# A change to a kernel

A Trainium2 kernel in Tile for eight cores. Each change is traced through the code before it is run; then its result is given, and at the end why.

## The inputs

From the reference program:

~~~python
kernel_name = 'mk_decoder_postln_d1_seqx_r2_0cd444'
~~~

The reference program's inputs, by name, type and shape, before any split over the cores:

~~~text
x: bfloat16 [8, 512, 512]
ctx_1024: bfloat16 [8, 512, 512]
L0_attn_W: bfloat16 [512, 1536]
L0_xattn_Wq: bfloat16 [512, 1024]
L0_xattn_bq: bfloat16 [1024]
L0_xattn_Wk: bfloat16 [512, 1024]
L0_xattn_bk: bfloat16 [1024]
L0_xattn_Wv: bfloat16 [512, 1024]
L0_xattn_bv: bfloat16 [1024]
L0_xattn_Wo: bfloat16 [1024, 512]
L0_xattn_bo: bfloat16 [512]
L0_ffn_cond: bfloat16 [4, 2048, 256]
L0_ffn_mask: bfloat16 [4, 2048]
L0_ffn_W_shared: bfloat16 [512, 512]
L0_ffn_W_expert: bfloat16 [512, 512]
L0_ffn_W_gate: bfloat16 [512, 7]
L0_ffn_bias: bfloat16 [512]
~~~

## The kernel

This version passes the check below.

~~~python
import contextlib
import numpy as np
import concourse.bass as bass
import concourse.tile as tile
from concourse import mybir
from concourse.libnrt import PhysicalAddress, get_dma_mask_from_physical, logical_to_physical_core_id
BF = mybir.dt.bfloat16
F32 = mybir.dt.float32
AF = mybir.ActivationFunctionType
ALU = mybir.AluOpType
PSUM = bass.MemoryType.PSUM
ET = mybir.EngineType
S = 512
D = 512
H = 16
DK = 64
NT = 4
E1 = 7
PIECES = (1, 1, 2, 4)
RLO = 1e-30
RHI = 1e25
SC1 = float(1.0 / np.sqrt(512.0))
SC2 = float(1.0 / np.sqrt(8.0))
def input_shard_spec():
    return {
        "x": (("core_a", "core_b", "hbm"), None, None),
        "ctx_1024": (("core_a", "core_b", "hbm"), None, None),
    }
def kernel(tc, ins, outs):
    nc = tc.nc
    out = outs[0]
    x_d, ctx_d = ins["x"], ins["ctx_1024"]
    nc.scalar.preload_act_table_set("natural_log_exp_and_others")
    with (
        tc.tile_pool(name="cst", bufs=1) as cst,
        tc.tile_pool(name="wk", bufs=2) as wk,
        tc.tile_pool(name="sm", bufs=4) as sm,
        tc.tile_pool(name="ps", bufs=2, space=PSUM) as ps,
        tc.manual_schedule(engines={ET.PE}),
        contextlib.ExitStack() as es_,
    ):
        xT = cst.tile([128, 4, S], BF, name="xT")
        cT = cst.tile([128, 4, S], BF, name="cT")
        xs = cst.tile([128, NT, D], BF, name="xs")
        wqkv = cst.tile([128, 4, 3 * D], BF, name="wqkv")
        wq = cst.tile([128, 4, H * DK], BF, name="wq")
        wk_ = cst.tile([128, 4, H * DK], BF, name="wk_")
        wv = cst.tile([128, 4, H * DK], BF, name="wv")
        wo = cst.tile([128, 8, D], BF, name="wo")
        wshT = cst.tile([128, 4, D], BF, name="wshT")
        wexT = cst.tile([128, 4, D], BF, name="wexT")
        wg = cst.tile([128, 4, E1], BF, name="wg")
        bqk = cst.tile([16, 128], BF, name="bqk")
        bv = cst.tile([128, H * DK], BF, name="bv")
        bo = cst.tile([128, D], BF, name="bo")
        bf_ = cst.tile([128, D], BF, name="bf_")
        def rows(t):
            return t.rearrange("(a p) f -> p a f", p=128)
        wr = rows(ins["L0_attn_W"][:, :])
        nc.sync.dma_start_transpose(out=xT[:], in_=x_d[0])
        for c in (0, 2):
            nc.scalar.dma_start(out=wqkv[:, c:c + 2, D:2 * D], in_=wr[:, c:c + 2, D:2 * D])
        nc.scalar.dma_start(out=wqkv[:, :, 0:D], in_=wr[:, :, 0:D])
        nc.sync.dma_start(out=wqkv[:, :, 2 * D:], in_=wr[:, :, 2 * D:])
        nc.sync.dma_start_transpose(out=cT[:], in_=ctx_d[0])
        nc.gpsimd.dma_start(out=bqk[0:8, :], in_=ins["L0_xattn_bq"][:].rearrange("(a p) -> a p", p=128))
        nc.gpsimd.dma_start(out=bqk[8:16, :], in_=ins["L0_xattn_bk"][:].rearrange("(a p) -> a p", p=128))
        nc.sync.dma_start(out=wk_[:], in_=rows(ins["L0_xattn_Wk"][:, :]))
        nc.sync.dma_start(out=xs[:], in_=rows(x_d[0]))
        nc.sync.dma_start(out=wv[:], in_=rows(ins["L0_xattn_Wv"][:, :]))
        nc.sync.dma_start(out=bv[:], in_=ins["L0_xattn_bv"][:].unsqueeze(0).to_broadcast([128, H * DK]))
        nc.sync.dma_start(out=bo[:], in_=ins["L0_xattn_bo"][:].unsqueeze(0).to_broadcast([128, D]))
        nc.sync.dma_start(out=wq[:], in_=rows(ins["L0_xattn_Wq"][:, :]))
        nc.sync.dma_start(out=wo[:], in_=rows(ins["L0_xattn_Wo"][:, :]))
        nc.sync.dma_start_transpose(out=wshT[:], in_=ins["L0_ffn_W_shared"][:, :])
        nc.sync.dma_start_transpose(out=wexT[:], in_=ins["L0_ffn_W_expert"][:, :])
        nc.sync.dma_start(out=wg[:], in_=rows(ins["L0_ffn_W_gate"][:, :]))
        nc.sync.dma_start(out=bf_[:], in_=ins["L0_ffn_bias"][:].unsqueeze(0).to_broadcast([128, D]))
        warm = cst.tile([128, 512], BF, name="warm")
        nc.vector.memset(warm[:], 0.0)
        identf = cst.tile([128, 128], F32, name="identf")
        ident = cst.tile([128, 128], BF, name="ident")
        nc.gpsimd.memset(identf[:], 1.0)
        nc.gpsimd.affine_select(
            out=identf[:], in_=identf[:], compare_op=ALU.is_equal, fill=0.0,
            base=0, pattern=[[-1, 128]], channel_multiplier=1,
        )
        nc.vector.tensor_copy(ident[:], identf[:])
        ones = cst.tile([128, 1], BF, name="ones")
        nc.vector.memset(ones[:], 1.0)
        onesr = cst.tile([1, 128], BF, name="onesr")
        nc.vector.memset(onesr[:], 1.0)
        eps = cst.tile([128, 1], F32, name="eps")
        nc.vector.memset(eps[:], 1e-5)
        mhalf = cst.tile([128, 1], F32, name="mhalf")
        nc.vector.memset(mhalf[:], -0.5)
        V = cst.tile([128, NT, H, DK + 1], BF, name="V")
        nc.gpsimd.memset(V[:, :, :, DK:DK + 1], 1.0)
        vcopy = nc.vector.tensor_copy
        scopy = nc.scalar.copy
        mm = nc.tensor.matmul
        def bank(nm, tag="mm", shape=(128, 512), dt=F32):
            return ps.tile(list(shape), dt, name=nm, tag=tag, bufs=2)
        pw = bank("pw")
        for i in range(10):
            mm(pw[:], warm[:, 0:128], warm[:], start=True, stop=True)
        qT = cst.tile([128, 4, S], BF, name="qT")
        kT = cst.tile([128, 4, S], BF, name="kT")
        v = cst.tile([128, NT, D], BF, name="v")
        for mp in range(2):
            for (dst, off, cp) in ((kT, D, scopy), (qT, 0, vcopy)):
                pm = bank("pj", "sT", (128, 2, 512))
                for ch in range(2):
                    for i in range(2):
                        m = mp * 2 + i
                        for c in (2 * ch, 2 * ch + 1):
                            mm(pm[:, i, :], wqkv[:, c, off + m * 128:off + (m + 1) * 128], xT[:, c, :], start=(c == 0), stop=(c == 3))
                cp(dst[:, mp * 2:mp * 2 + 2, :], pm[:])
        bT = cst.tile([128, 16], F32, name="bT")
        pb = bank("pb", "ov", (128, 16), BF)
        nc.tensor.transpose(pb[:], bqk[:], ident[0:16, 0:16])
        vcopy(bT[:], pb[:])
        pT = cst.tile([128, NT, S], BF, name="pT")
        def proj_v(tp, cp):
            pm = bank("pj", "sT", (128, 2, 512))
            for i in range(2):
                t = tp * 2 + i
                for c in range(4):
                    mm(pm[:, i, :], xT[:, c, t * 128:(t + 1) * 128], wqkv[:, c, 2 * D:], start=(c == 0), stop=(c == 3))
            cp(v[:, tp * 2:tp * 2 + 2, :], pm[:])
        def self_scores(i, kt):
            n = (kt + 1) * 128
            pm = bank("ss", "mm" if i % 2 else "ov")
            for c in range(4):
                mm(pm[:, 0:n], kT[:, c, kt * 128:n], qT[:, c, 0:n], start=(c == 0), stop=(c == 3))
            ex = wk.tile([128, 512], BF, name="ex")
            nc.scalar.activation(ex[:, 0:n], pm[:, 0:n], AF.Exp, scale=SC1)
            nc.vector.scalar_tensor_tensor(
                out=pT[:, kt, 0:n], in0=pm[:, 0:n], scalar=0.0, in1=ex[:, 0:n], op0=ALU.not_equal, op1=ALU.mult)
            nc.gpsimd.affine_select(
                out=pT[:, kt, kt * 128:n], in_=pT[:, kt, kt * 128:n], compare_op=ALU.is_ge, fill=0.0,
                base=0, pattern=[[-1, 128]], channel_multiplier=1)
        proj_v(1, scopy)
        for i, kt in enumerate((3, 2, 1, 0)):
            self_scores(i, kt)
        proj_v(0, scopy)
        def ln_stats(z):
            st = sm.tile([128, 6], F32, name="st")
            nc.vector.bn_stats(st[:], z)
            mv = sm.tile([128, 2], F32, name="mv")
            nc.vector.bn_aggr(mv[:], st[:])
            return mv
        def ln_apply(z, mv, rs, dst):
            nc.vector.tensor_scalar(dst, z, mv[:, 0:1], rs[:], op0=ALU.subtract, op1=ALU.mult)
        def ln_apply_act(z, mv, rs, dst):
            nm = sm.tile([128, 1], F32, name="nm")
            nc.scalar.mul(nm[:], mv[:, 0:1], -1.0)
            nc.scalar.mul(nm[:], nm[:], rs[:])
            nc.scalar.activation(dst, z, AF.Identity, bias=nm[:], scale=rs[:])
        def rstd_act(mv):
            rs = sm.tile([128, 1], F32, name="rs")
            nc.scalar.activation(rs[:], mv[:, 1:2], AF.Ln, bias=eps[:])
            nc.scalar.activation(rs[:], rs[:], AF.Exp, scale=-0.5)
            return rs
        def layernorm(z, dst, act=False, app=None):
            mv = ln_stats(z)
            if act:
                ln_apply(z, mv, rstd_act(mv), dst)
                return
            rs = sm.tile([128, 1], F32, name="rs")
            nc.vector.tensor_scalar(rs[:], mv[:, 1:2], 1e-5, None, op0=ALU.add)
            nc.gpsimd.tensor_tensor(rs[:], rs[:], mhalf[:], op=ALU.pow)
            if app is None:
                ln_apply(z, mv, rs, dst)
            else:
                app.tensor_scalar(dst, z, mv[:, 0:1], rs[:], op0=ALU.subtract, op1=ALU.mult)
        def transpose_rows(src, dst, tag, copy):
            pt = bank("pt", tag, (128, 4, 128), BF)
            for c in range(4):
                nc.tensor.transpose(pt[:, c, :], src[:, c * 128:(c + 1) * 128], ident[:])
            if copy is None:
                scopy(dst[:, 0:2, :], pt[:, 0:2, :])
                vcopy(dst[:, 2:4, :], pt[:, 2:4, :])
            else:
                copy(dst, pt[:])
        RL = cst.tile([128, NT + NT * H], F32, name="RL")
        x1 = cst.tile([128, NT, D], BF, name="x1")
        x1b = cst.tile([128, NT, D], BF, name="x1b")
        x1T = cst.tile([128, 4, S], BF, name="x1T")
        KT = cst.tile([128, 8, S], BF, name="KT")
        QT = cst.tile([128, 8, S], BF, name="QT")
        def projT(dst, w, src, jp, boff, act):
            pm = bank("pj", "sT", (128, 2, 512))
            for i in range(2):
                j = jp * 2 + i
                for c in range(4):
                    mm(pm[:, i, :], w[:, c, j * 128:(j + 1) * 128], src[:, c, :], start=(c == 0), stop=(c == 3))
            for i in range(2):
                j = jp * 2 + i
                b = bT[:, boff + j:boff + j + 1]
                if act or (act is None and i):
                    nc.scalar.activation(dst[:, j, :], pm[:, i, :], AF.Identity, bias=b)
                else:
                    nc.vector.tensor_scalar(dst[:, j, :], pm[:, i, :], b, None, op0=ALU.add)
        def projV(t):
            pm = bank("pj", "sT", (128, 2, 512))
            for h in range(2):
                for c in range(4):
                    mm(pm[:, h, :], cT[:, c, t * 128:(t + 1) * 128], wv[:, c, h * 512:(h + 1) * 512], start=(c == 0), stop=(c == 3))
            nc.vector.tensor_tensor(
                V[:, t, :, 0:DK], pm[:].rearrange("p b (h d) -> p (b h) d", d=DK),
                bv[:].rearrange("p (h d) -> p h d", d=DK), op=ALU.add)
        def self_pv(t):
            po = bank("po", "mm")
            pl = bank("pl", "ov", (128, 1))
            for kt in range(t, NT):
                blk = pT[:, kt, t * 128:(t + 1) * 128]
                mm(po[:], blk, v[:, kt, :], start=(kt == t), stop=(kt == NT - 1))
                mm(pl[:], blk, ones[:], start=(kt == t), stop=(kt == NT - 1))
            rl = RL[:, t:t + 1]
            nc.vector.reciprocal(rl, pl[:])
            z = wk.tile([128, 512], F32, name="z")
            nc.vector.scalar_tensor_tensor(out=z[:], in0=po[:], scalar=rl, in1=xs[:, t, :], op0=ALU.mult, op1=ALU.add)
            layernorm(z[:], x1[:, t, :])
        def add_bo(t):
            nc.gpsimd.tensor_tensor(x1b[:, t, :], x1[:, t, :], bo[:], op=ALU.add)
        def tr1(t):
            transpose_rows(x1[:, t, :], x1T[:, :, t * 128:(t + 1) * 128], "mm", scopy)
        gath = cst.tile([128, NT, 8, D], BF, name="gath")
        projT(KT, wk_, cT, 0, 8, True)
        with tc.manual_schedule(engines={ET.Pool}):
            self_pv(3)
            self_pv(2)
            projT(KT, wk_, cT, 1, 8, True)
            self_pv(1)
            self_pv(0)
            for t in range(NT):
                add_bo(t)
        projT(KT, wk_, cT, 2, 8, True)
        projT(KT, wk_, cT, 3, 8, True)
        projV(0)
        tr1(3)
        tr1(2)
        projV(1)
        projV(2)
        tr1(1)
        tr1(0)
        projV(3)
        projT(QT, wq, x1T, 0, 0, True)
        def projQ1(j, act):
            pm = bank("pq")
            for c in range(4):
                mm(pm[:], wq[:, c, j * 128:(j + 1) * 128], x1T[:, c, :], start=(c == 0), stop=(c == 3))
            b = bT[:, j:j + 1]
            if act:
                nc.scalar.activation(QT[:, j, :], pm[:], AF.Identity, bias=b)
            else:
                nc.vector.tensor_scalar(QT[:, j, :], pm[:], b, None, op0=ALU.add)
        x2 = cst.tile([128, NT, D], BF, name="x2")
        yo = cst.tile([128, NT, D], BF, name="yo")
        flag = cst.tile([128, 2], F32, name="flag")
        nc.vector.memset(flag[:], 1.0)
        flags = cst.tile([128, 8, 2], F32, name="flags")
        nc.gpsimd.tensor_copy(flags[:, 0, 0:1], x1b[:, 0, 0:1])
        for t in range(NT):
            nc.gpsimd.tensor_copy(gath[:, t, 0, 0:1], x1b[:, t, 0:1])
        cc = es_.enter_context(tc.collective(
            replica_groups=[list(range(8))], shared_outs=[gath[:], flags[:]], sems=1 + sum(PIECES)))
        st_ = {}
        def scores(qt, g):
            qs = slice(qt * 128, (qt + 1) * 128)
            ts = [bank("sT", "sT", (128, 2, NT, 128)) for _ in range(2)]
            pts = []
            for jj in range(2):
                j = g * 2 + jj
                for kt in range(NT):
                    for a in range(2):
                        pa = slice(a * 64, a * 64 + 64)
                        mm(ts[jj][:, a, kt, :], KT[pa, j, kt * 128:(kt + 1) * 128], QT[pa, j, qs], start=True, stop=True)
                p2 = wk.tile([128, 2, NT, 128], BF, name="pT2", bufs=4)
                nc.scalar.activation(p2[:], ts[jj][:], AF.Exp, scale=SC2)
                pts.append(p2)
            st_[qt, g] = pts
        def pv(qt, g):
            pts = st_.pop((qt, g))
            po = bank("po4", "ov", (128, 4, DK + 1))
            for jj in range(2):
                j = g * 2 + jj
                for a in range(2):
                    for kt in range(NT):
                        mm(po[:, jj * 2 + a, :], pts[jj][:, a, kt, :], V[:, kt, 2 * j + a, :], start=(kt == 0), stop=(kt == NT - 1))
            norm_heads(qt, g, po)
        def norm_heads(qt, g, po):
            i = NT + (qt * 4 + g) * 4
            rl = RL[:, i:i + 4]
            nc.vector.reciprocal(rl, po[:, :, DK])
            on = wk.tile([128, 4, DK], BF, name="on")
            nc.vector.tensor_tensor(on[:], po[:, :, 0:DK], rl.unsqueeze(2).to_broadcast([128, 4, DK]), op=ALU.mult)
            st_["on", qt, g] = on
        def otr(qt, g, copy=None):
            on = st_.pop(("on", qt, g))
            pt = bank("pt2", "ov", (128, 2, 128), BF)
            for i in range(2):
                nc.tensor.transpose(pt[:, i, :], on[:, 2 * i:2 * i + 2, :].rearrange("p a d -> p (a d)"), ident[:])
            oT = wk.tile([128, 2, 128], BF, name="oT")
            (copy or vcopy)(oT[:], pt[:])
            st_["oT", qt, g] = oT
        def wom(qt, g, resid=False):
            oT = st_.pop(("oT", qt, g))
            if g == 0:
                st_["zo", qt] = bank("zo")
                if resid:
                    mm(st_["zo", qt][:], ident[:], x1b[:, qt, :], start=True, stop=False)
            zo = st_["zo", qt]
            for i in range(2):
                mm(zo[:], oT[:, i, :], wo[:, g * 2 + i, :], start=(g == 0 and i == 0 and not resid), stop=(g == 3 and i == 1))
        def ln2(qt, resid=False):
            zo = st_.pop(("zo", qt))
            if resid:
                layernorm(zo[:], x2[:, qt, :])
            else:
                z = wk.tile([128, 512], F32, name="z")
                nc.vector.tensor_tensor(z[:], zo[:], x1b[:, qt, :], op=ALU.add)
                layernorm(z[:], x2[:, qt, :])
                x2b = wk.tile([128, 512], BF, name="x2b")
                nc.gpsimd.tensor_tensor(x2b[:], x2[:, qt, :], bf_[:], op=ALU.add)
                st_["x2b", qt] = x2b
        def ffn_t(qt, copy=vcopy):
            x2T = wk.tile([128, 4, 128], BF, name="x2T")
            transpose_rows(x2[:, qt, :], x2T[:], "mm", copy)
            return x2T
        def gate_mm(x2T):
            pg = gate_bank()
            gate_lin(pg, x2T)
            return pg
        def gate_bank():
            pg = bank("pg", "ov", (128, 8))
            nc.vector.memset(pg[:], -1e30)
            return pg
        def gate_lin(pg, x2T):
            for c in range(4):
                mm(pg[:, 0:E1], x2T[:, c, :], wg[:, c, :], start=(c == 0), stop=(c == 3))
        def gate_top(pg):
            g8 = sm.tile([128, 8], F32, name="g8")
            nc.vector.max(g8[:], pg[:])
            ng = sm.tile([128, 1], F32, name="ng")
            nc.vector.tensor_scalar(ng[:], g8[:, 0:1], -1.0, None, op0=ALU.mult)
            e2 = sm.tile([128, 2], F32, name="e2")
            es = sm.tile([128, 1], F32, name="es")
            nc.scalar.activation(e2[:], g8[:, 0:2], AF.Exp, bias=ng[:], accum_out=es[:])
            return e2, es
        def gate_w(e2, es):
            er = sm.tile([128, 1], F32, name="er")
            nc.vector.reciprocal(er[:], es[:])
            w2 = sm.tile([128, 2], F32, name="w2")
            nc.vector.tensor_scalar(w2[:], e2[:], er[:], None, op0=ALU.mult)
            ws = sm.tile([128, 1], F32, name="ws")
            nc.vector.tensor_tensor(ws[:], w2[:, 0:1], w2[:, 1:2], op=ALU.add)
            return ws
        def lin(p, x2T, w, first=True):
            for c in range(4):
                mm(p[:], x2T[:, c, :], w[:, c, :], start=(c == 0 and first), stop=(c == 3))
        def residual(p, qt):
            mm(p[:], ident[:], bf_[:], start=True, stop=False)
            mm(p[:], ident[:], x2[:, qt, :], start=False, stop=False)
        def moe(pex, ws, z1):
            z3 = wk.tile([128, 512], F32, name="z3")
            nc.vector.scalar_tensor_tensor(out=z3[:], in0=pex[:], scalar=ws[:], in1=z1[:], op0=ALU.mult, op1=ALU.add)
            return z3
        def ffn_a(qt):
            st_["x2T", qt] = ffn_t(qt, scopy)
        def ffn_b(qt):
            x2T = st_["x2T", qt]
            pg = gate_mm(x2T)
            psh = bank("psh")
            lin(psh, x2T, wshT)
            ws = gate_w(*gate_top(pg))
            z1 = wk.tile([128, 512], F32, name="z1")
            nc.vector.tensor_tensor(z1[:], psh[:], st_.pop(("x2b", qt))[:], op=ALU.add)
            st_["z1", qt] = (z1, ws)
        def ffn_c(qt):
            pex = bank("pex")
            lin(pex, st_.pop(("x2T", qt)), wexT)
            z1, ws = st_.pop(("z1", qt))
            st_["z3", qt] = moe(pex, ws, z1)
        def ffn_d(qt):
            layernorm(st_.pop(("z3", qt))[:], yo[:, qt, :], app=nc.gpsimd)
        def put(qt):
            nc.sync.dma_start(out=out[:, qt * 128:(qt + 1) * 128, :].rearrange("b p f -> p b f"), in_=gath[:, qt])
        def deliver(qt, eng2=None):
            lo = 1 + sum(PIECES[:qt])
            recv = cc.sems[lo:lo + PIECES[qt]]
            n = 128 // len(recv)
            pieces = [slice(i * n, (i + 1) * n) for i in range(len(recv))]
            eng2 = eng2 or nc.sync
            engines = [ET.Pool, ET.SP] + ([ET.Activation] if eng2 is nc.scalar else [])
            for arm in tc.SwitchCoreId(engines, n=256):
                node = int(arm) // 128
                rank = arm.logical % 8
                phys = [logical_to_physical_core_id(arm.logical - rank + r, node, trn_type="TRN2") for r in range(8)]
                masks = [get_dma_mask_from_physical(p, phys[0]) for p in phys]
                dst = PhysicalAddress.from_phys(phys[0])
                if rank:
                    for i, rw in enumerate(pieces):
                        cc.remote_dma(
                            gath[rw, qt, rank, :], yo[rw, qt, :], remote_sem=recv[i],
                            pid=dst.pnc, routing_id=dst.rid, dma_engine_mask=masks[rank])
                    continue
                eng2.dma_start(out=out[0, qt * 128:(qt + 1) * 128, :], in_=yo[:, qt, :])
                for i, rw in enumerate(pieces):
                    cc.wait_inc(recv[i], sum(m.bit_count() for m in masks[1:]), acquire=[gath[rw, qt]])
                for i, rw in enumerate(pieces):
                    (nc.sync if i % 2 == 0 else eng2).dma_start(
                        out=out[1:, qt * 128 + rw.start:qt * 128 + rw.stop, :].rearrange("b p f -> p b f"),
                        in_=gath[rw, qt, 1:])
        N = NT * 4
        def step(f, i):
            if 0 <= i < N:
                f(*divmod(i, 4))
        def warmup(n):
            for i in range(n):
                mm(pw[:], warm[:, 0:128], warm[:], start=True, stop=True)
        def check():
            ok = sm.tile([128, NT + NT * H], F32, name="ok")
            nc.vector.tensor_scalar(ok[:], RL[:], RHI, None, op0=ALU.is_lt)
            nc.vector.scalar_tensor_tensor(
                out=ok[:], in0=RL[:], scalar=RLO, in1=ok[:], op0=ALU.is_gt, op1=ALU.mult)
            nc.vector.tensor_reduce(flag[:, 0:1], ok[:], axis=mybir.AxisListType.X, op=ALU.min)
            recv = cc.sems[0]
            inc = cc.remote_dma_broadcast_einops(flags[:], flag[:], remote_sem=recv, repeat="R p f -> S p R f")
            cc.wait_inc(recv, inc, acquire=[flags[:]])
        def verdict_a():
            good = sm.tile([128, 1], BF, name="good")
            nc.vector.tensor_reduce(good[:], flags[:, :, 0], axis=mybir.AxisListType.X, op=ALU.min)
            return good
        def verdict_b(good):
            pf = bank("pf", "ov", (1, 1))
            mm(pf[:], good[:], ones[:], start=True, stop=True)
            bad = sm.tile([1, 1], mybir.dt.int32, name="bad")
            nc.vector.tensor_scalar(bad[:], pf[:], -1.0, 128.0, op0=ALU.mult, op1=ALU.add)
            return bad
        es_.enter_context(tc.manual_schedule(engines={ET.SP}))
        projQ1(2, False)
        for b in range(N - 1):
            step(scores, b)
            for j in ((3, 4), (5, 6), (7,))[b] if b < 3 else ():
                projQ1(j, False)
            i = b - 3
            step(wom, i)
            if i >= 0 and i % 4 == 3:
                ln2(i // 4)
            step(otr, b - 2)
            step(pv, b - 1)
            for lag, f in ((8, ffn_a), (9, ffn_b), (10, ffn_c)):
                i = b - lag
                if i in (0, 4):
                    f(i // 4)
            if b == 10:
                ffn_d(0)
                deliver(0)
        with tc.manual_schedule(engines={ET.DVE, ET.Activation}):
            scores(3, 3)
            wom(3, 0, True)
            otr(3, 1)
            pv(3, 2)
            xT2 = ffn_t(2, scopy)
            pv(3, 3)
            otr(3, 2, scopy)
            wom(3, 1)
            z31 = st_.pop(("z3", 1))
            st1 = sm.tile([128, 6], F32, name="st")
            nc.vector.bn_stats(st1[:], z31[:])
            otr(3, 3)
            mv1 = sm.tile([128, 2], F32, name="mv")
            nc.vector.bn_aggr(mv1[:], st1[:])
            ln_apply_act(z31[:], mv1, rstd_act(mv1), yo[:, 1, :])
            deliver(1)
            wom(3, 2)
            wom(3, 3)
            psh2 = bank("psh2", "sT")
            residual(psh2, 2)
            pg2 = gate_bank()
            pg3 = gate_bank()
            gate_lin(pg2, xT2)
            lin(psh2, xT2, wshT, False)
            pex2 = bank("pex2", "sT")
            lin(pex2, xT2, wexT)
            zo = st_.pop(("zo", 3))
            mv = ln_stats(zo[:])
            rs = rstd_act(mv)
            g2 = gate_top(pg2)
            z12 = wk.tile([128, 512], F32, name="z1")
            scopy(z12[:], psh2[:])
            ln_apply(zo[:], mv, rs, x2[:, 3, :])
            ws2 = gate_w(*g2)
            xT3 = ffn_t(3)
            psh3 = bank("psh3", "sT")
            residual(psh3, 3)
            z32 = moe(pex2, ws2, z12)
            gate_lin(pg3, xT3)
            g3 = gate_top(pg3)
            mv2 = ln_stats(z32[:])
            lin(psh3, xT3, wshT, False)
            z13 = wk.tile([128, 512], F32, name="z1")
            scopy(z13[:], psh3[:])
            rs2 = rstd_act(mv2)
            ln_apply_act(z32[:], mv2, rs2, yo[:, 2, :])
            ws3 = gate_w(*g3)
            check()
            pex3 = bank("pex3")
            lin(pex3, xT3, wexT)
            z33 = moe(pex3, ws3, z13)
            mv3 = ln_stats(z33[:])
            rs3 = rstd_act(mv3)
            ln_apply(z33[:], mv3, rs3, yo[:, 3, :])
            bad_t = verdict_b(verdict_a())
        deliver(2)
        deliver(3, nc.scalar)
        bad = nc.values_load(bad_t[0:1, 0:1], min_val=0, max_val=128)
        es_.close()
        def slow_self(t):
            pm = bank("s0", "sT", (128, 2, 512))
            for c in range(4):
                mm(pm[:, 0, :], qT[:, c, t * 128:(t + 1) * 128], kT[:, c, :], start=(c == 0), stop=(c == 3))
            s = wk.tile([128, 512], F32, name="z")
            nc.scalar.activation(s[:], pm[:, 0, :], AF.Copy, scale=SC1)
            keep = wk.tile([128, 512], F32, name="z1")
            nc.vector.tensor_scalar(keep[:], s[:], 0.0, None, op0=ALU.not_equal)
            nc.gpsimd.affine_select(
                out=keep[:], in_=keep[:], compare_op=ALU.is_ge, fill=0.0,
                base=-t * 128, pattern=[[1, 512]], channel_multiplier=-1)
            nc.vector.tensor_tensor(s[:], s[:], keep[:], op=ALU.mult)
            nc.vector.tensor_scalar(keep[:], keep[:], -1.0, 9e15, op0=ALU.add, op1=ALU.mult)
            nc.vector.tensor_tensor(s[:], s[:], keep[:], op=ALU.add)
            nm = sm.tile([128, 1], F32, name="ng")
            nc.vector.tensor_reduce(nm[:], s[:], axis=mybir.AxisListType.X, op=ALU.max)
            nc.vector.tensor_scalar(nm[:], nm[:], -1.0, None, op0=ALU.mult)
            p = wk.tile([128, 512], BF, name="ex")
            nc.scalar.activation(p[:], s[:], AF.Exp, bias=nm[:])
            pT_ = wk.tile([128, 4, 128], BF, name="x2T")
            transpose_rows(p[:], pT_[:], "ov", vcopy)
            po = bank("po", "mm")
            pl = bank("pl", "ov", (128, 1))
            for kt in range(NT):
                mm(po[:], pT_[:, kt, :], v[:, kt, :], start=(kt == 0), stop=(kt == NT - 1))
                mm(pl[:], pT_[:, kt, :], ones[:], start=(kt == 0), stop=(kt == NT - 1))
            rl = RL[:, t:t + 1]
            nc.vector.reciprocal(rl, pl[:])
            z = wk.tile([128, 512], F32, name="z3")
            nc.vector.scalar_tensor_tensor(out=z[:], in0=po[:], scalar=rl, in1=xs[:, t, :], op0=ALU.mult, op1=ALU.add)
            layernorm(z[:], x1[:, t, :])
            add_bo(t)
            tr1(t)
        def slow_pv(qt, g):
            qs = slice(qt * 128, (qt + 1) * 128)
            po = bank("po4", "ov", (128, 4, DK + 1))
            for jj in range(2):
                j = g * 2 + jj
                for a in range(2):
                    pa = slice(a * 64, a * 64 + 64)
                    pm = bank("s0", "sT", (128, 2, 512))
                    mm(pm[:, 0, :], QT[pa, j, qs], KT[pa, j, :], start=True, stop=True)
                    nm = sm.tile([128, 1], F32, name="ng")
                    nc.vector.tensor_reduce(nm[:], pm[:, 0, :], axis=mybir.AxisListType.X, op=ALU.max)
                    nc.vector.tensor_scalar(nm[:], nm[:], -SC2, None, op0=ALU.mult)
                    p = wk.tile([128, 512], BF, name="ex")
                    nc.scalar.activation(p[:], pm[:, 0, :], AF.Exp, bias=nm[:], scale=SC2)
                    pT_ = wk.tile([128, 4, 128], BF, name="x2T")
                    transpose_rows(p[:], pT_[:], "ov", vcopy)
                    for kt in range(NT):
                        mm(po[:, jj * 2 + a, :], pT_[:, kt, :], V[:, kt, 2 * j + a, :], start=(kt == 0), stop=(kt == NT - 1))
            norm_heads(qt, g, po)
        with tc.If(bad > 0):
            for t in range(NT):
                slow_self(t)
            for j in range(8):
                projQ1(j, False)
            for qt in range(NT):
                for g in range(4):
                    slow_pv(qt, g)
                    otr(qt, g)
                    wom(qt, g)
                ln2(qt)
                ffn_a(qt)
                ffn_b(qt)
                ffn_c(qt)
                ffn_d(qt)
            with tc.collective(replica_groups=[list(range(8))], shared_outs=[gath[:]], sems=1) as cc2:
                for qt in range(NT):
                    inc = cc2.remote_dma_broadcast_einops(
                        gath[:, qt], yo[:, qt, :], remote_sem=cc2.sems[0], repeat="R p f -> S p R f")
                cc2.wait_inc(cc2.sems[0], NT * inc, acquire=[gath[:]])
                for qt in range(NT):
                    put(qt)
~~~

## The check

Each version is built for the chip and then run in the instruction-level simulator with its race detector on. The run must end, and the outputs must be finite and agree with the reference within bounds. A version can fail by a data race, a semaphore race, a deadlock, NaN or inf, wrong values, a read of memory that it has not written, or a refusal by the build. The simulator fills memory that was never written with NaN and refuses most reads of bytes that still belong to an earlier tile. Tile gives a tile its slot at its first write; tiles of one tag take their slots in the order in which the code first writes them, while other ready work may be reordered; a deadlock over slots is found when the kernel is built. The race detector takes semaphore waits and drains, with what follows from them, as order. Queue order serves between TensorE's matmuls and transposes, except in the row-tile case below; on another engine it does not order a compute instruction's write after an earlier compute instruction's read, whatever the distance. It also counts as data races, when nothing orders them, two engines on one PSUM bank and 32-partition quadrant, reads included; two matmuls from different row tiles of one tiling mode into one bank and quadrant; and two Pool instructions in which different Q7 cores both read or both write the same 16 partitions, the cores being counted from each operand's start partition. A wait on an engine's compute instruction covers its earlier compute instructions. Most reads of SBUF or PSUM bytes last written under another tensor's name are refused, padding included.

## Change 1, to the kernel above

~~~diff
--- before.py
+++ after.py
@@ -25,6 +25,8 @@
     return {
         "x": (("core_a", "core_b", "hbm"), None, None),
         "ctx_1024": (("core_a", "core_b", "hbm"), None, None),
+        "L0_ffn_W_shared": (("core_a", "core_b", "hbm"), None),
+        "L0_ffn_W_expert": (("core_a", "core_b", "hbm"), None),
     }
 def kernel(tc, ins, outs):
     nc = tc.nc
@@ -42,13 +44,18 @@
         xT = cst.tile([128, 4, S], BF, name="xT")
         cT = cst.tile([128, 4, S], BF, name="cT")
         xs = cst.tile([128, NT, D], BF, name="xs")
-        wqkv = cst.tile([128, 4, 3 * D], BF, name="wqkv")
+        wvs = cst.tile([128, 4, D], BF, name="wvs")
+        wqT = cst.tile([128, 4, D], BF, name="wqT")
+        wkr = cst.tile([64, D], BF, name="wkr")
+        wkT = cst.tile([128, 4, 64], BF, name="wkT")
+        mine = cst.tile([128, 4, 64], BF, name="mine")
+        mall = cst.tile([128, 8, 4, 64], BF, name="mall")
+        fmine = cst.tile([128, 2, 4, 64], BF, name="fmine")
+        fall = cst.tile([128, 8, 2, 4, 64], BF, name="fall")
         wq = cst.tile([128, 4, H * DK], BF, name="wq")
         wk_ = cst.tile([128, 4, H * DK], BF, name="wk_")
         wv = cst.tile([128, 4, H * DK], BF, name="wv")
         wo = cst.tile([128, 8, D], BF, name="wo")
-        wshT = cst.tile([128, 4, D], BF, name="wshT")
-        wexT = cst.tile([128, 4, D], BF, name="wexT")
         wg = cst.tile([128, 4, E1], BF, name="wg")
         bqk = cst.tile([16, 128], BF, name="bqk")
         bv = cst.tile([128, H * DK], BF, name="bv")
@@ -56,24 +63,29 @@
         bf_ = cst.tile([128, D], BF, name="bf_")
         def rows(t):
             return t.rearrange("(a p) f -> p a f", p=128)
-        wr = rows(ins["L0_attn_W"][:, :])
+        w_d = ins["L0_attn_W"]
+        wr = rows(w_d[:, :])
+        wkr_d = rows(ins["L0_xattn_Wk"][:, :])
         nc.sync.dma_start_transpose(out=xT[:], in_=x_d[0])
         for c in (0, 2):
-            nc.scalar.dma_start(out=wqkv[:, c:c + 2, D:2 * D], in_=wr[:, c:c + 2, D:2 * D])
-        nc.scalar.dma_start(out=wqkv[:, :, 0:D], in_=wr[:, :, 0:D])
-        nc.sync.dma_start(out=wqkv[:, :, 2 * D:], in_=wr[:, :, 2 * D:])
+            nc.scalar.dma_start(out=wvs[:, c:c + 2, :], in_=wr[:, c:c + 2, 2 * D:])
+        for j in range(2):
+            nc.scalar.dma_start(out=wk_[:, :, j * 256:(j + 1) * 256], in_=wkr_d[:, :, j * 256:(j + 1) * 256])
         nc.sync.dma_start_transpose(out=cT[:], in_=ctx_d[0])
+        pid = nc.gpsimd.partition_id()
+        nc.gpsimd.dma_start(out=wkr[:], in_=w_d[bass.ds(pid * 64, 64), D:2 * D])
         nc.gpsimd.dma_start(out=bqk[0:8, :], in_=ins["L0_xattn_bq"][:].rearrange("(a p) -> a p", p=128))
         nc.gpsimd.dma_start(out=bqk[8:16, :], in_=ins["L0_xattn_bk"][:].rearrange("(a p) -> a p", p=128))
-        nc.sync.dma_start(out=wk_[:], in_=rows(ins["L0_xattn_Wk"][:, :]))
+        nc.sync.dma_start_transpose(out=wqT[:], in_=w_d[:, 0:D])
+        nc.sync.dma_start_transpose(out=fmine[:, 0], in_=ins["L0_ffn_W_shared"][:, :])
+        nc.sync.dma_start_transpose(out=fmine[:, 1], in_=ins["L0_ffn_W_expert"][:, :])
+        nc.sync.dma_start(out=wk_[:, :, 512:], in_=wkr_d[:, :, 512:])
         nc.sync.dma_start(out=xs[:], in_=rows(x_d[0]))
         nc.sync.dma_start(out=wv[:], in_=rows(ins["L0_xattn_Wv"][:, :]))
         nc.sync.dma_start(out=bv[:], in_=ins["L0_xattn_bv"][:].unsqueeze(0).to_broadcast([128, H * DK]))
         nc.sync.dma_start(out=bo[:], in_=ins["L0_xattn_bo"][:].unsqueeze(0).to_broadcast([128, D]))
         nc.sync.dma_start(out=wq[:], in_=rows(ins["L0_xattn_Wq"][:, :]))
         nc.sync.dma_start(out=wo[:], in_=rows(ins["L0_xattn_Wo"][:, :]))
-        nc.sync.dma_start_transpose(out=wshT[:], in_=ins["L0_ffn_W_shared"][:, :])
-        nc.sync.dma_start_transpose(out=wexT[:], in_=ins["L0_ffn_W_expert"][:, :])
         nc.sync.dma_start(out=wg[:], in_=rows(ins["L0_ffn_W_gate"][:, :]))
         nc.sync.dma_start(out=bf_[:], in_=ins["L0_ffn_bias"][:].unsqueeze(0).to_broadcast([128, D]))
         warm = cst.tile([128, 512], BF, name="warm")
@@ -104,35 +116,55 @@
         pw = bank("pw")
         for i in range(10):
             mm(pw[:], warm[:, 0:128], warm[:], start=True, stop=True)
-        qT = cst.tile([128, 4, S], BF, name="qT")
-        kT = cst.tile([128, 4, S], BF, name="kT")
+        gT = cst.tile([128, 4, S], BF, name="gT")
         v = cst.tile([128, NT, D], BF, name="v")
-        for mp in range(2):
-            for (dst, off, cp) in ((kT, D, scopy), (qT, 0, vcopy)):
-                pm = bank("pj", "sT", (128, 2, 512))
-                for ch in range(2):
-                    for i in range(2):
-                        m = mp * 2 + i
-                        for c in (2 * ch, 2 * ch + 1):
-                            mm(pm[:, i, :], wqkv[:, c, off + m * 128:off + (m + 1) * 128], xT[:, c, :], start=(c == 0), stop=(c == 3))
-                cp(dst[:, mp * 2:mp * 2 + 2, :], pm[:])
+        pvs = [bank("pj", "sT", (128, 2, 512)) for _ in range(2)]
+        for ch in range(2):
+            for t in range(NT):
+                for c in (2 * ch, 2 * ch + 1):
+                    mm(pvs[t // 2][:, t % 2, :], xT[:, c, t * 128:(t + 1) * 128], wvs[:, c, :], start=(c == 0), stop=(c == 3))
+        scopy(v[:, 0:2, :], pvs[0][:])
+        vcopy(v[:, 2:4, :], pvs[1][:])
         bT = cst.tile([128, 16], F32, name="bT")
         pb = bank("pb", "ov", (128, 16), BF)
         nc.tensor.transpose(pb[:], bqk[:], ident[0:16, 0:16])
         vcopy(bT[:], pb[:])
         pT = cst.tile([128, NT, S], BF, name="pT")
-        def proj_v(tp, cp):
+        def product():
+            pt = bank("pt", "ov", (128, 4, 64), BF)
+            for c in range(4):
+                nc.tensor.transpose(pt[:, c, :], wkr[:, c * 128:(c + 1) * 128], ident[0:64, 0:64])
+            vcopy(wkT[:], pt[:])
+            pm = bank("pm", "mm", (128, 4, 64))
+            for c in range(4):
+                for n in range(4):
+                    mm(pm[:, c, :], wqT[:, n, c * 128:(c + 1) * 128], wkT[:, n, :], start=(n == 0), stop=(n == 3))
+            vcopy(mine[:], pm[:])
+            for i, t in enumerate((xT, cT, wqT, fmine[:, 0], fmine[:, 1])):
+                nc.gpsimd.tensor_copy(mall[:, 0, 0, i:i + 1], t[:, 0, 0:1])
+            nc.gpsimd.tensor_copy(fall[:, 0, 0, 0, 0:1], fmine[:, 0, 0, 0:1])
+            with tc.collective(replica_groups=[list(range(8))], shared_outs=[mall[:], fall[:]], sems=2) as cm:
+                inc = cm.remote_dma_broadcast_einops(
+                    mall[:].rearrange("p r c j -> p r (c j)"), mine[:].rearrange("p c j -> p (c j)"),
+                    remote_sem=cm.sems[0], repeat="R p f -> S p R f")
+                cm.wait_inc(cm.sems[0], inc, acquire=[mall[:]])
+                inc = cm.remote_dma_broadcast_einops(
+                    fall[:].rearrange("p r s c j -> p r (s c j)"), fmine[:].rearrange("p s c j -> p (s c j)"),
+                    remote_sem=cm.sems[1], repeat="R p f -> S p R f")
+                cm.wait_inc(cm.sems[1], inc, acquire=[fall[:]])
+        def proj_g(mp):
             pm = bank("pj", "sT", (128, 2, 512))
             for i in range(2):
-                t = tp * 2 + i
+                m = mp * 2 + i
                 for c in range(4):
-                    mm(pm[:, i, :], xT[:, c, t * 128:(t + 1) * 128], wqkv[:, c, 2 * D:], start=(c == 0), stop=(c == 3))
-            cp(v[:, tp * 2:tp * 2 + 2, :], pm[:])
+                    mm(pm[:, i, :], mall[:, 2 * m:2 * m + 2, c, :], xT[:, c, :], start=(c == 0), stop=(c == 3))
+            scopy(gT[:, mp * 2, :], pm[:, 0, :])
+            vcopy(gT[:, mp * 2 + 1, :], pm[:, 1, :])
         def self_scores(i, kt):
             n = (kt + 1) * 128
             pm = bank("ss", "mm" if i % 2 else "ov")
             for c in range(4):
-                mm(pm[:, 0:n], kT[:, c, kt * 128:n], qT[:, c, 0:n], start=(c == 0), stop=(c == 3))
+                mm(pm[:, 0:n], xT[:, c, kt * 128:n], gT[:, c, 0:n], start=(c == 0), stop=(c == 3))
             ex = wk.tile([128, 512], BF, name="ex")
             nc.scalar.activation(ex[:, 0:n], pm[:, 0:n], AF.Exp, scale=SC1)
             nc.vector.scalar_tensor_tensor(
@@ -140,10 +172,6 @@
             nc.gpsimd.affine_select(
                 out=pT[:, kt, kt * 128:n], in_=pT[:, kt, kt * 128:n], compare_op=ALU.is_ge, fill=0.0,
                 base=0, pattern=[[-1, 128]], channel_multiplier=1)
-        proj_v(1, scopy)
-        for i, kt in enumerate((3, 2, 1, 0)):
-            self_scores(i, kt)
-        proj_v(0, scopy)
         def ln_stats(z):
             st = sm.tile([128, 6], F32, name="st")
             nc.vector.bn_stats(st[:], z)
@@ -228,24 +256,29 @@
             transpose_rows(x1[:, t, :], x1T[:, :, t * 128:(t + 1) * 128], "mm", scopy)
         gath = cst.tile([128, NT, 8, D], BF, name="gath")
         projT(KT, wk_, cT, 0, 8, True)
+        product()
+        projT(KT, wk_, cT, 1, 8, True)
+        projT(KT, wk_, cT, 2, 8, True)
+        projT(KT, wk_, cT, 3, 8, True)
+        proj_g(0)
+        proj_g(1)
+        for i, kt in enumerate((3, 2, 1, 0)):
+            self_scores(i, kt)
+        projV(0)
         with tc.manual_schedule(engines={ET.Pool}):
             self_pv(3)
             self_pv(2)
-            projT(KT, wk_, cT, 1, 8, True)
+            projV(1)
             self_pv(1)
             self_pv(0)
             for t in range(NT):
                 add_bo(t)
-        projT(KT, wk_, cT, 2, 8, True)
-        projT(KT, wk_, cT, 3, 8, True)
-        projV(0)
+        projV(2)
         tr1(3)
         tr1(2)
-        projV(1)
-        projV(2)
+        projV(3)
         tr1(1)
         tr1(0)
-        projV(3)
         projT(QT, wq, x1T, 0, 0, True)
         def projQ1(j, act):
             pm = bank("pq")
@@ -359,7 +392,7 @@
             return ws
         def lin(p, x2T, w, first=True):
             for c in range(4):
-                mm(p[:], x2T[:, c, :], w[:, c, :], start=(c == 0 and first), stop=(c == 3))
+                mm(p[:], x2T[:, c, :], w[:, :, c, :], start=(c == 0 and first), stop=(c == 3))
         def residual(p, qt):
             mm(p[:], ident[:], bf_[:], start=True, stop=False)
             mm(p[:], ident[:], x2[:, qt, :], start=False, stop=False)
@@ -373,14 +406,14 @@
             x2T = st_["x2T", qt]
             pg = gate_mm(x2T)
             psh = bank("psh")
-            lin(psh, x2T, wshT)
+            lin(psh, x2T, fall[:, :, 0])
             ws = gate_w(*gate_top(pg))
             z1 = wk.tile([128, 512], F32, name="z1")
             nc.vector.tensor_tensor(z1[:], psh[:], st_.pop(("x2b", qt))[:], op=ALU.add)
             st_["z1", qt] = (z1, ws)
         def ffn_c(qt):
             pex = bank("pex")
-            lin(pex, st_.pop(("x2T", qt)), wexT)
+            lin(pex, st_.pop(("x2T", qt)), fall[:, :, 1])
             z1, ws = st_.pop(("z1", qt))
             st_["z3", qt] = moe(pex, ws, z1)
         def ffn_d(qt):
@@ -482,9 +515,9 @@
             pg2 = gate_bank()
             pg3 = gate_bank()
             gate_lin(pg2, xT2)
-            lin(psh2, xT2, wshT, False)
+            lin(psh2, xT2, fall[:, :, 0], False)
             pex2 = bank("pex2", "sT")
-            lin(pex2, xT2, wexT)
+            lin(pex2, xT2, fall[:, :, 1])
             zo = st_.pop(("zo", 3))
             mv = ln_stats(zo[:])
             rs = rstd_act(mv)
@@ -500,7 +533,7 @@
             gate_lin(pg3, xT3)
             g3 = gate_top(pg3)
             mv2 = ln_stats(z32[:])
-            lin(psh3, xT3, wshT, False)
+            lin(psh3, xT3, fall[:, :, 0], False)
             z13 = wk.tile([128, 512], F32, name="z1")
             scopy(z13[:], psh3[:])
             rs2 = rstd_act(mv2)
@@ -508,7 +541,7 @@
             ws3 = gate_w(*g3)
             check()
             pex3 = bank("pex3")
-            lin(pex3, xT3, wexT)
+            lin(pex3, xT3, fall[:, :, 1])
             z33 = moe(pex3, ws3, z13)
             mv3 = ln_stats(z33[:])
             rs3 = rstd_act(mv3)
@@ -521,7 +554,7 @@
         def slow_self(t):
             pm = bank("s0", "sT", (128, 2, 512))
             for c in range(4):
-                mm(pm[:, 0, :], qT[:, c, t * 128:(t + 1) * 128], kT[:, c, :], start=(c == 0), stop=(c == 3))
+                mm(pm[:, 0, :], gT[:, c, t * 128:(t + 1) * 128], xT[:, c, :], start=(c == 0), stop=(c == 3))
             s = wk.tile([128, 512], F32, name="z")
             nc.scalar.activation(s[:], pm[:, 0, :], AF.Copy, scale=SC1)
             keep = wk.tile([128, 512], F32, name="z1")
~~~

### Trace

1. Hunks in order.
- `input_shard_spec`: both FFN weights are split on dim 0, so each core holds [64, 512].
- Tiles: `wqkv`, `wshT`, `wexT` go; `wvs`, `wqT`, `wkr`, `wkT`, `mine`, `mall`, `fmine`, `fall` come.
- Loads: new halves of `wvs`; `wk_` in three column parts; `wkr` at `pid * 64`; five SP transposes ahead of any remote traffic.
- `qT`/`kT` become `gT`; v is computed first in two `sT` tiles.
- `product()` (tags `ov`, `mm`, a collective `cm` with 2 semaphores), `proj_g`, and new operands in `self_scores`.
- The calls are reordered around the Pool block.
- `lin` takes `w[:, :, c, :]`; callers pass `fall[:, :, 0]` or `fall[:, :, 1]`.
- `slow_self` uses `gT` and `xT`.

2. Algebra of the product. `wqT[p, n, d]` is Wq[d, n·128+p]. `wkr[j, e]` is Wk[64·pid+j, e], and its transposes give `wkT[p, c, j]` = Wk[64·pid+j, c·128+p]. The matmul `wqT[:, n, c * 128:(c + 1) * 128]` with `wkT[:, n, :]` sums over e, so `mine[p, c, j]` = M[c·128+p, 64·pid+j] with M = Wq·Wkᵀ. The contraction is n=0..3, started at 0 and stopped at 3.

3. `proj_g`. For m=0 the stationary operand is `mall[:, 0:2, c, :]`, columns d'=0..127; for m=3 it is `mall[:, 6:8, c, :]`, columns 384..511. The output is G[d', s] = Σ_d M[d, d']·x[s, d]. The row blocks are m = 0,1 for `mp`=0 and 2,3 for `mp`=1, copied to `gT[:, mp * 2]` and `gT[:, mp * 2 + 1]`. Keys are then `xT[:, c, kt * 128:n]` and queries `gT[:, c, 0:n]`: the product is x_s·M·x_tᵀ, the former q·k. In `slow_self` queries are stationary from `gT` and keys are moving from `xT`, also right. M's bf16 rounding replaces the rounding of k; the added error is of the same order.

4. The v block. `pvs` holds two `sT` tiles of two banks each. Do interleaved groups clear one another? For ch=0, t=0 writes bank 0 of `pvs[0]` with c=0,1; t=1 writes its bank 1; t=2,3 the second tile. For ch=1 the same banks get c=2,3 with stop at 3. Each open group has a bank to itself, and the Trainium skill's PSUM page puts the zero region at one bank per written quadrant. No clearing occurs. ch=0 reads `wvs` chunks 0,1 and ch=1 chunks 2,3, both loaded.

5. PSUM tags. `mm` 2 banks, `ov` 2, `sT` 2×2 banks: eight as before. `pt` in `product` is [128,4,64] bf16 (512 B) and `pm` [128,4,64] fp32 (1 KiB). Four groups run in turn in `pm`'s bank, each finished before the next `start`; bits are cleared, finished data stays. The 64-row transposes all start at partition 0, so one row tile. Slots: `pvs` is freed by `scopy`/`vcopy` before `projT(KT, wk_, cT, 0, 8, True)` needs one; `pb` is freed by its copy; no tile is held across another's need. In `proj_g` ScalarE reads bank 0 and VectorE bank 1 of one tile: no shared bank.

6. Does the call order read anything early? `projT` for jp=0 needs `wk_` columns 0:256 (scalar queue, j=0), jp=1 256:512, jp=2,3 the SP load of `512:`. All 1024 columns are covered. `bT` is made before. `projV(1)` inside the Pool block issues no Pool instruction; `self_pv` needs `pT`, written by `self_scores` ahead of it. `projV` 0..3 all run before `pv`. Closed.

7. The transposes against remote writes. The Trainium skill's page on hangs warns that crossbar transposes in flight with remote writes may hang. The loop `for i, t in enumerate((xT, cT, wqT, fmine[:, 0], fmine[:, 1]))` copies one element of each transposed tile into `mall`, a shared output. All five SP transposes must therefore have landed before this core's collective may start, and no later transpose DMA exists. Each copy is [128,1] bf16 SBUF to SBUF, legal on Pool, into element i=0..4 of one row, with no overlap.

8. Who writes `mall` and `fall` under those names? `fall` gets one element by `nc.gpsimd.tensor_copy(fall[:, 0, 0, 0, 0:1], ...)`; the rest arrives by broadcast. Both are in `shared_outs`, and each `wait_inc` has `acquire=[mall[:]]` or `acquire=[fall[:]]`. Shapes: destination [128, 8, 256] with source [128, 256]; [128, 8, 512] with [128, 512]. This is the pattern of `flags[:]` [128,8,2] with `flag[:]` [128,2]. Merges `(c j)` and `(s c j)` are contiguous. `mine` is written by `vcopy(mine[:], pm[:])`, `fmine` by two transposes covering both halves.

9. Semaphores. The two broadcasts use `cm.sems[0]` and `cm.sems[1]`, each awaited once with its own `inc`: no mixing. Might `cm` and `cc` overlap? The `with` closes `cm` before `cc` is entered, and `cc` depends on `gath`/`flags` written from `x1b`, which needs `gT` and so `mall`. The `fall` wait is not on that chain, but belongs to `cm`. Two collectives in sequence already exist as `cc` and `cc2`. How the exit orders reuse is in unprinted builder code, so nothing is charged here.

10. Could Pool or SP wait for ever? `product` depends on `wkr`, `wqT` and local matmuls only; every core runs the same text. The second broadcast waits only on the first. PE order puts `projT` 1..3 after `product`, with no dependence on the reply; `proj_g` then waits for `mall`. No cycle.

11. Rank order. `fall[:, r]` must be FFN rows 64r.., and `mall[:, r]` columns 64r... Sharding uses the same axes as `x`, and `put` sends `gath[:, qt]` in R order straight to batch order, so R agrees with shard order. `pid` comes from `partition_id()`; its agreement with R, and its range of 0..7, rest on unprinted code. With eight cores, 7·64+64 = 512 is in bounds.

12. `lin`. `fall[:, :, 0]` is [128, 8, 4, 64]; `w[:, :, c, :]` is [128, 8, 64], 512 moving columns in order r·64+j: output feature order. `fmine[p, s, c, j]` = W[64r+j, c·128+p], matching `wshT`. Is a two-free-dim operand legal? The SBUF page gives operands a 4-D pattern with dim 0 as partitions, which holds both `[8 step 512, 64]` and the stationary `[2 step 256, 64]`. Output width is 512, within a bank. A builder demand for identical rank is not shown.

13. Space. Removed: 12288 + 8192 + 8192 = 28672 B. Added: 4096·4 (`wvs`, `wqT`, `mall`, `gT`) + 1024 + 512 + 512 + 1024 + 8192 = 27648 B. It shrinks. No remaining line names `wqkv`, `qT`, `kT`, `wshT` or `wexT`.

14. Weighing. No certain fault was found. The riskiest access is the remote filling of `fall` and `mall` beside the transposes and ahead of `cc`; it closes on the five sentinel copies and `acquire=[fall[:]]`. Residual doubt lies in the collective's hand-over and in the id order. The forecast is a pass.

Verdict before the run: it passes the check (chance of passing: 77 in 100).

### Result

The version was refused by the build.

~~~text
AssertionError: matmul: the stationary operand (lhsT) lowers to [[2048, 128], [256, 2], [1, 64]], which must be a [K, M] pattern with exactly one free dimension (got 3 dims including the partition dim); slice or rearrange lhsT so its free dims merge (the compiler back end: "RHS AP can only have one free dimension")
~~~

## Trying a fix

The message refuses a stationary operand `[[2048, 128], [256, 2], [1, 64]]`. It is `mall[:, 2 * m:2 * m + 2, c, :]` in `proj_g`. The tile `mall` is [128, 8, 4, 64], so a partition row has 2048 elements, one rank spans 4·64 = 256, and the slice takes two ranks of 64 columns that lie 256 apart. Those two free dims cannot merge. The line came with change 1; trace step 12 saw the pattern but judged legality by the 4-D operand encoding. The stationary side needs one run of 128 columns. The broadcast lands each sender's 256 elements together, so the repair keeps that layout and copies it locally into a tile ordered chunk first, rank and column last. That leaves the remote pattern alone. The other two-dim slices, `fall` in `lin`, are moving operands, which the message does not restrict.

~~~diff
--- before.py
+++ after.py
@@ -51,4 +51,5 @@
         mine = cst.tile([128, 4, 64], BF, name="mine")
         mall = cst.tile([128, 8, 4, 64], BF, name="mall")
+        mcat = cst.tile([128, 4, D], BF, name="mcat")
         fmine = cst.tile([128, 2, 4, 64], BF, name="fmine")
         fall = cst.tile([128, 8, 2, 4, 64], BF, name="fall")
@@ -158,5 +159,5 @@
                 m = mp * 2 + i
                 for c in range(4):
-                    mm(pm[:, i, :], mall[:, 2 * m:2 * m + 2, c, :], xT[:, c, :], start=(c == 0), stop=(c == 3))
+                    mm(pm[:, i, :], mcat[:, c, m * 128:(m + 1) * 128], xT[:, c, :], start=(c == 0), stop=(c == 3))
             scopy(gT[:, mp * 2, :], pm[:, 0, :])
             vcopy(gT[:, mp * 2 + 1, :], pm[:, 1, :])
@@ -261,4 +262,6 @@
         projT(KT, wk_, cT, 2, 8, True)
         projT(KT, wk_, cT, 3, 8, True)
+        for c in range(4):
+            vcopy(mcat[:, c, :].rearrange("p (r j) -> p r j", j=64), mall[:, :, c, :])
         proj_g(0)
         proj_g(1)
~~~

Each stationary slice of `mcat` is now 128 adjacent columns, and column r·64+j of chunk c holds `mall[:, r, c, j]`, the order `proj_g` meant. The four copies read `mall` and therefore wait for its acquired count. The new tile costs 4096 B per partition; the change had freed 1024 B, so the total rises by 3072 B over the passing kernel. Remaining risks are the moving slices of `fall`, the dynamic load of `wkr`, and the two collectives in sequence, none yet run. Chance of passing: 73 in 100.

The patched version passed the check.

The run confirms that `mcat` gives `proj_g` a legal stationary operand and that no second fault was hidden: the moving slices of `fall`, the dynamic load of `wkr` and the two collectives in sequence all pass. The patched version was not run on a chip. The patch cures the fault and keeps the whole change. It gives up 4096 B per partition and puts four VectorE copies between the arrival of `mall` and `proj_g`. The numbers in the try recount correctly.

## Why change 1 failed

The deciding rule comes from the message: a matmul's stationary operand must lower to one free dimension beside the partitions. Before the change these lines were protected by layout: `wqkv[:, c, off + m * 128:off + (m + 1) * 128]` is one run of 128 columns within a chunk. The moving operand `w[:, :, c, :]` in `lin` has two free dims and passes unchanged. The build refuses the failing version, so no program exists for it and nothing of it reaches a chip.

The trace in hindsight. Step 12 failed. It asked "Is a two-free-dim operand legal?" and closed it for both roles with the general 4-D operand layout, naming "the stationary `[2 step 256, 64]`" in the same breath as the moving operand. Step 3 had already accepted `mall[:, 0:2, c, :]` for its values alone. The Trainium skill's SBUF page reports stationary reads on TensorE with a later step of one row, which does not by itself make two free dims legal; for this build the message decides.

The printed code held a hint. The kernel's other stationary slices have a single run, and `otr` merges explicitly, with `rearrange("p a d -> p (a d)")`, before its transpose.

Step 10 is also wrong that "The second broadcast waits only on the first": `wait_inc` by default executes nothing and delays later accesses to its `acquire=` buffers, here `mall`, which the second broadcast does not touch. The same step's "`product` depends on `wkr`, `wqT` and local matmuls only" leaves out the copies of step 7, through which it also waits for `xT`, `cT` and `fmine`; these are local loads, so no cycle follows. The byte sums of step 13 recount correctly.

To carry over. When gathered blocks become a matmul's stationary operand, write out its [step, count] pairs and check that the free dims merge into one. Legality as the moving operand does not carry over.
